# A change to a kernel

A Trainium2 kernel in raw Bass. Each change is traced through the code before it is run; then its result is given, and at the end why.

## The inputs

From the reference program:

~~~python
kernel_name = 'mk_adj_resnorm_d4_adj_r2_63b20f'
~~~

The reference program's inputs, by name, type and shape:

~~~text
x: float32 [64, 128, 128]
adj: float32 [64, 128, 128]
L0_gnn_W: float32 [128, 256]
L0_gnn_b: float32 [128]
L1_gnn_W: float32 [128, 128]
L1_gnn_a: float32 [256]
L2_gnn_weight: float32 [128, 128]
L2_gnn_bias: float32 [128]
L3_gnn_W1: float32 [256, 128]
L3_gnn_b1: float32 [128]
L3_gnn_W2: float32 [128, 128]
L3_gnn_b2: float32 [128]
L3_gnn_gamma: float32 [128]
L3_gnn_beta: float32 [128]
~~~

## The kernel

This version passes the check below. Parts that the changes do not touch are left out, as marked.

~~~python
from contextlib import ExitStack
import concourse.bass as bass
from concourse import mybir
F32 = mybir.dt.float32
BF16 = mybir.dt.bfloat16
ALU = mybir.AluOpType
ACT = mybir.ActivationFunctionType
AX = mybir.AxisListType
EPS = 1e-5
SLOPE = 0.2
def graph_layers_kernel(nc, x, adj, w0, b0, w1, a1, w2, b2, e_w1, e_b1, e_w2, e_b2, e_gamma, e_beta, out):
    GRAPHS, N, D = x.shape
    P = 128
    assert N == P and D == P
    G = 4
    GROUPS = GRAPHS // G
    GW = G * P
    J = 16
    CHUNKS = P // J
    BANK = 4
    BANKS = J // BANK
    PIECE = 8
    PIECES = P // PIECE
    PER = J // PIECE
    WIDE = 8
    REDUCE_AT = 10
    INVERT_AT = 12
    WEIGH_AT = 14
    HR = 4
    AHEAD = 2
    with ExitStack() as ctx:
        def sb(name, shape, dt=F32):
            return ctx.enter_context(nc.sbuf_tensor(name, shape, dt))
        def sem(name):
            return ctx.enter_context(nc.semaphore(name))
# ... lines 36 to 43 left out
        w1_sb = sb("w1_sb", [P, P])
        a1B = sb("a1B", [P, 2 * P])
        u = sb("u", [P, 2])
        u_dstB = sb("u_dstB", [P, P])
        w2_sb = sb("w2_sb", [P, P])
        b2B = sb("b2B", [P, P])
        e_w1_sb = sb("e_w1_sb", [P, 2, P])
# ... lines 51 to 58 left out
        mean_c = sb("mean_c", [P, 2])
        eps_c = sb("eps_c", [P, 1])
        half_c = sb("half_c", [P, G])
        xq = sb("xq", [P, G, P])
        adjq = sb("adjq", [P, G, P])
        xT = sb("xT", [P, G, P])
        proj = sb("proj", [P, G, P])
        y0 = sb("y0", [P, G, P])
        x1T = sb("x1T", [P, G, P])
        h1 = sb("h1", [P, G, P])
        att = sb("att", [P, G, P])
# ... lines 70 to 79 left out
        rdeg = sb("rdeg", [P, G])
        dis = sb("dis", [P, GRAPHS])
        dtmp = sb("dtmp", [P, 3, G])
        src = sb("src", [P, G])
        soft = sb("soft", [P, 5, G])
        lnst = [sb(f"lnst{k}", [P, G, 6]) for k in range(3)]
        lnmv = [sb(f"lnmv{k}", [P, G, 2]) for k in range(3)]
        lnve = [sb(f"lnve{k}", [P, G]) for k in range(3)]
        lnrs = [sb(f"lnrs{k}", [P, G]) for k in range(3)]
        hid = sb("hid", [P, HR, PIECE, P])
        sq = sb("sq", [P, 2, WIDE, P])
        junk = sb("junk", [P, J - WIDE, P])
        ss = sb("ss", [P, 2, J])
# ... lines 93 to 101 left out
        psum = ctx.enter_context(nc.psum_tensor("psum", [P, 8, 512], F32))
        bank = [psum[:, k, :] for k in range(8)]
        def z_of(c, m, n=1):
            at = (c % 2) * J + m
            return psum[:, :, :].rearrange("p k n -> p (k n)")[:, at * P:(at + n) * P]
        def graphs_of(k):
            return bank[k][:, :].rearrange("p (g n) -> p g n", g=G)
        def per_graph(t):
            return t[:, :].unsqueeze(2).to_broadcast([P, G, P])
# ... lines 111 to 120 left out
        s_xte = sem("xT_ready")
# ... lines 122 to 124 left out
        s_d0 = sem("vector_L0_step")
        s_rs = [sem(f"rsqrt_ready{k}") for k in range(3)]
        s_ve = [sem(f"variance_ready{k}") for k in range(3)]
# ... lines 128 to 133 left out
        s_x1e = sem("x1T_ready")
        s_h = sem("h_and_scores_in_psum")
        s_he = sem("h_ready")
        s_src = sem("src_score_ready")
        s_d1 = sem("vector_L1_step")
        s_nm = sem("scores_ready")
        s_ex = sem("exp_ready")
        s_att = sem("attention_ready")
        s_at = sem("attention_T_in_psum")
# ... lines 143 to 147 left out
        s_x2k = sem("x2_kept")
        s_x2t = sem("x2T_in_psum")
        s_x2e = sem("x2T_ready")
        s_tr = sem("adjT_in_psum")
        s_tre = sem("adjT_ready")
        s_su = sem("support_in_psum")
        s_sue = sem("support_ready")
        s_xb = sem("x2_plus_bias_ready")
        s_cv = sem("convolved_in_psum")
        s_d2 = sem("vector_L2_step")
# ... lines 158 to 160 left out
        s_ab = sem("a_and_b_in_psum")
        s_abe = sem("a_and_b_ready")
        s_x3b = sem("residual_ready")
        s_bt = sem("beta_times_degree")
        s_pre = sem("sums_ready")
        s_hid = sem("hidden_ready")
        s_z = sem("z_bank_ready")
# ... lines 168 to 179 left out
        s_out = sem("result_stored")
        def cols(t, q):
            return t[:, bass.ds(q * G, G), :]
        block = ctx.enter_context(nc.Block())
        @block.sync
        def _(sp):
            def row(ap):
                return ap.rearrange("(a n) -> a n", a=1).to_broadcast([P, ap.shape[0]])
            for dst, s in ((w0_sb[:, :], w0), (w1_sb[:, :], w1), (w2_sb[:, :], w2),
                           (e_w1_sb[:, :, :], e_w1.rearrange("(t h) k -> h t k", t=2)),
                           (e_w2_sb[:, :], e_w2), (e_b1_sb[:, :], e_b1.rearrange("(k a) -> k a", a=1)),
                           (a1B[:, :], row(a1)), (b2B[:, :], row(b2)), (gammaB[:, :], row(e_gamma)),
                           (betaB[:, :], row(e_beta)), (rowB[:, 0, :], row(b0)), (rowB[:, 1, :], row(e_b2))):
                sp.dma_start(dst, s).then_inc(s_w, 16)
            def group(t, q):
                return t[bass.ds(q * G, G), :, :].rearrange("g n d -> n g d")
            def kept(q):
                sp.wait_ge(s_all, q * 32)
                sp.dma_start(cols(x_all, q), group(x, q)).then_inc(s_all, 16)
                sp.dma_start(cols(adj_all, q), group(adj, q)).then_inc(s_all, 16)
            def for_l0(q):
                sp.wait_ge(s_xq, q * 16)
                sp.wait_ge(s_xt, q)
                sp.dma_start(xq[:, :, :], group(x, q)).then_inc(s_xq, 16)
                sp.wait_ge(s_aq, q * 16)
                sp.wait_ge(s_ag, q)
                sp.dma_start(adjq[:, :, :], group(adj, q)).then_inc(s_aq, 16)
            def for_l2(q):
                sp.wait_ge(s_r, q * 16)
                sp.wait_ge(s_tr, q)
                sp.dma_start(adjr[:, :, :], group(adj, q)).then_inc(s_r, 16)
            for_l0(0)
            kept(0)
            kept(1)
            for_l0(1)
            for_l2(0)
            with sp.Fori(2, GROUPS) as q:
                kept(q)
                for_l0(q)
                for_l2(q - 1)
            for_l2(GROUPS - 1)
            with sp.Fori(0, GRAPHS) as b:
                sp.wait_ge(s_res, b + 1)
                sp.dma_start(out[bass.ds(b, 1), :, :].rearrange("g n d -> n g d"),
                             x_all[:, bass.ds(b, 1), :]).then_inc(s_out, 16)
            sp.wait_ge(s_out, 16 * GRAPHS)
        @block.tensor
        def _(pe):
            def transposes(k, source):
                for g in range(G):
                    last = nc.tensor.transpose(bank[k][:, g * P:(g + 1) * P], source[:, g, :], ident[:, :])
                return last
            pe.wait_ge(s_w, 16 * 12)
            pe.wait_ge(s_cst, 1)
            nc.tensor.transpose(bank[0][:, 0:P], w0_sb[:, 0:P], ident[:, :])
            nc.tensor.transpose(bank[0][:, P:2 * P], w0_sb[:, P:2 * P], ident[:, :]).then_inc(s_wT, 1)
            pe.wait_ge(s_wready, 1)
            def l0_transpose(q):
                pe.wait_ge(s_xq, (q + 1) * 16)
                pe.wait_ge(s_x1e, q)
                transposes(0, xq).then_inc(s_xt, 1)
            def l0_project(q):
                pe.wait_ge(s_xte, q + 1)
                pe.wait_ge(s_ve[0], q)
                nc.tensor.matmul(bank[1][:, :], ones16[:, :], bias16[:, 0, :, :], start=True, stop=False,
                                 skip_group_check=True)
                for g in range(G):
                    nc.tensor.matmul(bank[1][:, g * P:(g + 1) * P], xT[:, g, :], w0T[:, 0, :],
                                     start=False, stop=(g == G - 1), skip_group_check=True)
                for g in range(G):
                    last = nc.tensor.matmul(bank[2][:, g * P:(g + 1) * P], xT[:, g, :], w0T[:, 1, :],
                                            start=True, stop=True)
                last.then_inc(s_xp, 1)
            def l0_aggregate(q):
                pe.wait_ge(s_aq, (q + 1) * 16)
                pe.wait_ge(s_pe, q + 1)
                for g in range(G):
                    last = nc.tensor.matmul(bank[2][:, g * P:(g + 1) * P], adjq[:, g, :], proj[:, g, :],
                                            start=True, stop=True)
                last.then_inc(s_ag, 1)
            def l0_x1T(q):
                pe.wait_ge(s_x1, q + 1)
                transposes(0, y0).then_inc(s_x1t, 1)
            def l1_scores(q):
                pe.wait_ge(s_x1e, q + 1)
                pe.wait_ge(s_d1, q)
                for g in range(G):
                    nc.tensor.matmul(bank[3][:, g * P:(g + 1) * P], x1T[:, g, :], w1_sb[:, :], start=True, stop=True)
                pe.wait_ge(s_ate, q)
                nc.tensor.matmul(bank[4][:, :], u_dstB[:, :], x1T[:, :, :], start=True, stop=True)
                pe.wait_ge(s_x2e, q)
                for g in range(G):
                    last = nc.tensor.matmul(bank[5][:, 2 * g:2 * g + 2], x1T[:, g, :], u[:, 0:2],
                                            start=True, stop=True)
                last.then_inc(s_h, 1)
            def l1_transpose(q):
                pe.wait_ge(s_att, q + 1)
                transposes(4, att).then_inc(s_at, 1)
            def l1_attend(q):
                pe.wait_ge(s_ate, q + 1)
                pe.wait_ge(s_he, q + 1)
                for g in range(G):
                    last = nc.tensor.matmul(bank[3][:, g * P:(g + 1) * P], attT[:, g, :], h1[:, g, :],
                                            start=True, stop=True)
                last.then_inc(s_mh, 1)
            def l1_x2T(q):
                pe.wait_ge(s_x2, q + 1)
                transposes(5, y1).then_inc(s_x2t, 1)
            def l2_adjT(q):
                pe.wait_ge(s_r, (q + 1) * 16)
                pe.wait_ge(s_abe, q)
                transposes(6, adjr).then_inc(s_tr, 1)
            def l2_support(q):
                pe.wait_ge(s_x2e, q + 1)
                for g in range(G):
                    last = nc.tensor.matmul(bank[7][:, g * P:(g + 1) * P], x2T[:, g, :], w2_sb[:, :],
                                            start=True, stop=True)
                last.then_inc(s_su, 1)
            def l2_convolve(q):
                pe.wait_ge(s_tre, q + 1)
                pe.wait_ge(s_sue, q + 1)
                for g in range(G):
                    last = nc.tensor.matmul(bank[6][:, g * P:(g + 1) * P], adjT[:, g, :], supp[:, g, :],
                                            start=True, stop=True)
                last.then_inc(s_cv, 1)
            def l2_x3T(q):
                pe.wait_ge(s_x3, q + 1)
                transposes(7, y2).then_inc(s_x3t, 1)
            def l3_inputs(q):
                pe.wait_ge(s_x3e, q + 1)
                nc.tensor.matmul(bank[6][:, :], e_w1_sb[:, 0, :], x3T[:, :, :], start=True, stop=True)
                nc.tensor.matmul(bank[7][:, :], e_w1_sb[:, 1, :], x3T[:, :, :], start=True, stop=True)\
                    .then_inc(s_ab, 1)
            def layers(t, l0, l1, l2):
                if l2: l2_adjT(t - 2)
                if l0: l0_transpose(t)
                if l1: l1_scores(t - 1)
                if l2: l2_support(t - 2)
                if l0: l0_project(t)
                if l2: l2_convolve(t - 2)
                if l1: l1_transpose(t - 1)
                if l0: l0_aggregate(t)
                if l1: l1_attend(t - 1)
                if l2: l2_x3T(t - 2)
                if l2: l3_inputs(t - 2)
                if l0: l0_x1T(t)
                if l1: l1_x2T(t - 1)
            layers(0, True, False, False)
            layers(1, True, True, False)
            layers(2, True, True, True)
            with pe.Fori(3, GROUPS) as t:
                layers(t, True, True, True)
            layers(GROUPS, False, True, True)
            layers(GROUPS + 1, False, False, True)
            pe.wait_ge(s_abe, GROUPS)
            pe.wait_ge(s_ve[0], GROUPS)
            pe.wait_ge(s_d1, GROUPS)
            def edge_graph(b, first):
                for c in range(CHUNKS):
                    for k in range(BANKS):
                        piece = c * PER + k * BANK // PIECE
                        if k * BANK % PIECE == 0:
                            pe.wait_ge(s_hid, b * PIECES + piece + 1)
                        if not (first and c < 2):
                            pe.wait_ge(s_acc, b * P + (c - 2) * J + (k + 1) * BANK)
                        nc.tensor.matmul(z_of(c, k * BANK, BANK), ones16[:, :], bias16[:, 1, :, :],
                                         start=True, stop=False, skip_group_check=True)
                        for m in range(BANK):
                            last = nc.tensor.matmul(z_of(c, k * BANK + m),
                                                    hid[:, piece % HR, (k * BANK + m) % PIECE, :], w2c[:, :],
                                                    start=False, stop=(m == BANK - 1), skip_group_check=True)
                        last.then_inc(s_z, 1)
# ... lines 352 to 355 left out
        def _(act):
            def copy_bank(dst, k):
                return nc.scalar.activation(dst, graphs_of(k), ACT.Copy)
            act.wait_ge(s_wT, 1)
            nc.scalar.activation(w0T[:, :, :], bank[0][:, 0:2 * P].rearrange("p (t n) -> p t n", t=2), ACT.Copy)\
                .then_inc(s_set, 1)
            def l0_xT(q):
                act.wait_ge(s_xt, q + 1)
                act.wait_ge(s_xp, q)
                copy_bank(xT[:, :, :], 0).then_inc(s_xte, 1)
            def l0_proj(q):
                act.wait_ge(s_xp, q + 1)
                act.wait_ge(s_ag, q)
                copy_bank(proj[:, :, :], 2).then_inc(s_pe, 1)
            def l0_x1T(q):
                act.wait_ge(s_x1t, q + 1)
                act.wait_ge(s_h, q)
                copy_bank(x1T[:, :, :], 0).then_inc(s_x1e, 1)
            def l1_h(q):
                act.wait_ge(s_h, q + 1)
                act.wait_ge(s_att, q)
                nc.scalar.activation(src[:, :], bank[5][:, 0:2 * G].rearrange("p (g t) -> p g t", t=2)[:, :, 0],
                                     ACT.Copy).then_inc(s_src, 1)
                act.wait_ge(s_mh, q)
                copy_bank(h1[:, :, :], 3).then_inc(s_he, 1)
            def l1_exp(q):
                act.wait_ge(s_nm, q + 1)
                for g in range(G):
                    last = nc.scalar.activation(att[:, g, :], att[:, g, :], ACT.Exp, bias=soft[:, 1, g:g + 1],
                                                accum_out=soft[:, 2, g:g + 1])
                last.then_inc(s_ex, 1)
            def l1_attT(q):
                act.wait_ge(s_at, q + 1)
                act.wait_ge(s_mh, q)
                copy_bank(attT[:, :, :], 4).then_inc(s_ate, 1)
            def l1_relu(q):
                act.wait_ge(s_mh, q + 1)
                act.wait_ge(s_x2t, q)
                nc.scalar.activation(y1[:, :, :], graphs_of(3), ACT.Relu, scale=1.0 - SLOPE).then_inc(s_rl, 1)
            def l1_x2T(q):
                act.wait_ge(s_x2t, q + 1)
                act.wait_ge(s_su, q)
                copy_bank(x2T[:, :, :], 5).then_inc(s_x2e, 1)
            def l2_adjT(q):
                act.wait_ge(s_tr, q + 1)
                act.wait_ge(s_cv, q)
                copy_bank(adjT[:, :, :], 6).then_inc(s_tre, 1)
            def l2_support(q):
                act.wait_ge(s_su, q + 1)
                act.wait_ge(s_dis, q + 1)
                act.wait_ge(s_d2, 2 * q)
                for g in range(G):
                    last = nc.scalar.activation(supp[:, g, :], bank[7][:, g * P:(g + 1) * P], ACT.Copy,
                                                scale=dis[:, bass.ds(q * G + g, 1)])
                last.then_inc(s_sue, 1)
            def l2_x3T(q):
                act.wait_ge(s_x3t, q + 1)
                act.wait_ge(s_ab, q)
                copy_bank(x3T[:, :, :], 7).then_inc(s_x3e, 1)
            def l3_inputs(q):
                act.wait_ge(s_ab, q + 1)
                nc.scalar.activation(cols(aT_all, q), graphs_of(6), ACT.Identity, bias=e_b1_sb[:, 0:1])
                copy_bank(cols(bT_all, q), 7).then_inc(s_abe, 1)
            def layers(t, l0, l1, l2):
                if l2: l2_adjT(t - 2)
                if l0: l0_xT(t)
                if l1: l1_h(t - 1)
                if l2: l2_support(t - 2)
                if l0: l0_proj(t)
                if l1: l1_exp(t - 1)
                if l1: l1_attT(t - 1)
                if l1: l1_relu(t - 1)
                if l2: l2_x3T(t - 2)
                if l2: l3_inputs(t - 2)
                if l0: l0_x1T(t)
                if l1: l1_x2T(t - 1)
            layers(0, True, False, False)
            layers(1, True, True, False)
            layers(2, True, True, True)
            with act.Fori(3, GROUPS) as t:
                layers(t, True, True, True)
            layers(GROUPS, False, True, True)
            layers(GROUPS + 1, False, False, True)
            def relu(n, h):
                act.wait_ge(s_pre, n + 1)
                nc.scalar.activation(hid[:, h % HR, :, :], hid[:, h % HR, :, :], ACT.Relu).then_inc(s_hid, 1)
            SPLIT = 8
            def squares(g, c, part):
# ... lines 444 to 461 left out
            def finish_deviation(b):
                act.wait_ge(s_fin, 3 * b + 3)
                nc.scalar.activation(fsd[:, 0:1], fmv[:, 1:2], ACT.Sqrt, bias=eps_c[:, 0:1]).then_inc(s_fsd, 1)
            def edge_graph(b, first, last):
                for c in range(CHUNKS):
                    g = b * CHUNKS + c
                    for part in range(PER):
                        squares(g, c, part)
                        h = c * PER + part + AHEAD
                        if not (last and h >= PIECES):
                            relu(b * PIECES + h, h)
                    deviation(g, c)
                    if c == 5 and not first:
                        finish_deviation(b - 1)
# ... lines 476 to 483 left out
        def _(pool):
# ... lines 485 to 490 left out
            nc.gpsimd.affine_select(out=ident[:, :], in_=ident[:, :], compare_op=ALU.not_equal, fill=1.0,
                                    base=0, pattern=[[-1, P]], channel_multiplier=1).then_inc(s_cst, 1)
            def rsqrt(k, q):
                pool.wait_ge(s_ve[k], q + 1)
                nc.gpsimd.tensor_tensor(lnrs[k][:, :], lnve[k][:, :], half_c[:, :], ALU.pow).then_inc(s_rs[k], 1)
            def degree(q):
                pool.wait_ge(s_ds, q + 1)
                nc.gpsimd.tensor_tensor(dtmp[:, 2, :], dtmp[:, 1, :], half_c[:, :], ALU.pow).then_inc(s_dp, 1)
            def l1_residual(q):
                pool.wait_ge(s_rl, q + 1)
                pool.wait_ge(s_x1k, q + 1)
                nc.gpsimd.tensor_tensor(y1[:, :, :], y1[:, :, :], cols(x_all, q), ALU.add).then_inc(s_xr, 1)
            def l2_bias(q):
                pool.wait_ge(s_x2k, q + 1)
                pool.wait_ge(s_d2, 2 * q)
                nc.gpsimd.tensor_tensor(x2b[:, :, :], cols(x_all, q),
                                        b2B[:, :].unsqueeze(1).to_broadcast([P, G, P]), ALU.add).then_inc(s_xb, 1)
            pool.wait_ge(s_wready, 1)
            def layers(t, l0, l1, l2):
                if l2: l2_bias(t - 2)
                if l0: degree(t)
                if l1: l1_residual(t - 1)
                if l2: rsqrt(2, t - 2)
                if l0: rsqrt(0, t)
                if l1: rsqrt(1, t - 1)
            layers(0, True, False, False)
            layers(1, True, True, False)
            layers(2, True, True, True)
            with pool.Fori(3, GROUPS) as t:
                layers(t, True, True, True)
            layers(GROUPS, False, True, True)
            layers(GROUPS + 1, False, False, True)
            def sums(b, h, first):
                if not (first and h < HR):
                    pool.wait_ge(s_z, (b * PIECES + h - HR + 1) * (PIECE // BANK))
                nc.gpsimd.tensor_tensor(hid[:, h % HR, :, :],
                                        aT_all[:, bass.ds(b, 1), :].to_broadcast([P, PIECE, P]),
                                        bT_all[:, bass.ds(b, 1), h * PIECE:(h + 1) * PIECE]
                                        .rearrange("p g j -> p (g j)").unsqueeze(2).to_broadcast([P, PIECE, P]),
                                        ALU.add).then_inc(s_pre, 1)
            def scale(b):
                pool.wait_ge(s_fin, 3 * b + 1)
                nc.gpsimd.tensor_tensor(fin[:, 1, :], fin[:, 0, :], gammaB[:, :], ALU.mult).then_inc(s_gam, 1)
                pool.wait_ge(s_gam, 2 * b + 1)
                nc.gpsimd.tensor_tensor(fin[:, 2, :], fin[:, 1, :],
                                        x_all[:, bass.ds(b, 1), :].rearrange("p g n -> p (g n)"), ALU.add)\
                    .then_inc(s_gam, 1)
            def halve(g, c):
                slot = c % 2
                pool.wait_ge(s_sq, g + 1)
                nc.gpsimd.tensor_tensor(sq[:, slot, :, 0:P // 2], sq[:, slot, :, 0:P // 2], sq[:, slot, :, P // 2:P],
                                        ALU.add).then_inc(s_half, 1)
            SCALE_AT = 6
# ... lines 544 to 559 left out
        def _(dve):
            steps = [0]
            s_v = sem("vector_setup")
            def step(ins):
                steps[0] += 1
                ins.then_inc(s_v, 1)
                dve.wait_ge(s_v, steps[0])
            dve.wait_ge(s_w, 16 * 12)
            dve.wait_ge(s_cst, 1)
            step(nc.vector.memset(carrier[:, :], 0.0))
            for t in range(2):
                step(nc.vector.tensor_tensor_reduce(junk[:, 0, :], w1_sb[:, :], a1B[:, t * P:(t + 1) * P], 1.0, 0.0,
                                                    ALU.mult, ALU.add, u[:, t:t + 1]))
            step(nc.vector.tensor_copy(u_dstB[:, :], u[:, 1:2].to_broadcast([P, P])))
            step(nc.vector.tensor_reduce(mean_c[:, 0:1], e_w2_sb[:, :], AX.X, ALU.add))
            step(nc.vector.tensor_reduce(mean_c[:, 1:2], rowB[:, 1, :], AX.X, ALU.add))
            step(nc.vector.tensor_scalar(mean_c[:, :], mean_c[:, :], 1.0 / P, None, ALU.mult))
# ... lines 577 to 600 left out
            def wait_apart(s, count):
                dve.wait_ge(s, count)
                nc.vector.tensor_copy(carrier[:, 1:2], carrier[:, 0:1])
# ... lines 604 to 610 left out
            def l0_degree(q):
                dve.wait_ge(s_all, (q + 1) * 32)
                d = deg[:, bass.ds(q * G, G)]
                nc.vector.tensor_reduce(d, cols(adj_all, q), AX.X, ALU.add).then_inc(s_dg, 1)
                dve.wait_ge(s_dg, 3 * q + 1)
                nc.vector.tensor_scalar(dtmp[:, 0, :], d, 1.0, 0.0, ALU.add, ALU.is_equal).then_inc(s_dg, 1)
                nc.vector.reciprocal(rdeg[:, :], d)
                dve.wait_ge(s_dg, 3 * q + 2)
                nc.vector.scalar_tensor_tensor(out=dtmp[:, 1, :], in0=d, scalar=1.0, in1=dtmp[:, 0, :],
                                               op0=ALU.add, op1=ALU.add).then_inc(s_ds, 1)
                nc.vector.tensor_scalar(dtmp[:, 0, :], dtmp[:, 0, :], -1.0, 1.0, ALU.mult, ALU.add)\
                    .then_inc(s_dg, 1)
            s_dg = sem("degree_step")
            def l0_dis(q):
                dve.wait_ge(s_dp, q + 1)
                dve.wait_ge(s_dg, 3 * q + 3)
                nc.vector.tensor_tensor(dis[:, bass.ds(q * G, G)], dtmp[:, 2, :], dtmp[:, 0, :], ALU.mult)\
                    .then_inc(s_dis, 1)
            def l0_sum(q):
                dve.wait_ge(s_ag, q + 1)
                dve.wait_ge(s_x1t, q)
                nc.vector.tensor_tensor(y0[:, :, :], graphs_of(2), per_graph(rdeg), ALU.mult).then_inc(s_d0, 1)
                dve.wait_ge(s_d0, 3 * q + 1)
                nc.vector.tensor_tensor(y0[:, :, :], graphs_of(1), y0[:, :, :], ALU.add).then_inc(s_d0, 1)
                dve.wait_ge(s_d0, 3 * q + 2)
                nc.vector.scalar_tensor_tensor(out=y0[:, :, :], in0=y0[:, :, :], scalar=0.0, in1=cols(x_all, q),
                                               op0=ALU.max, op1=ALU.add).then_inc(s_d0, 1)
                dve.wait_ge(s_d0, 3 * q + 3)
                norm_stats(0, y0, q)
            def l0_norm(q):
                normalise(0, y0, q, s_x1)
                wait_apart(s_x1, q + 1)
                nc.vector.tensor_copy(cols(x_all, q), y0[:, :, :]).then_inc(s_x1k, 1)
            def l1_scores(q):
                dve.wait_ge(s_h, q + 1)
                dve.wait_ge(s_src, q + 1)
                dve.wait_ge(s_at, q)
                nc.vector.tensor_reduce(soft[:, 0, :], graphs_of(4), AX.X, ALU.max).then_inc(s_sf, 1)
                nc.vector.tensor_tensor(att[:, :, :], graphs_of(4), per_graph(src), ALU.add).then_inc(s_sf, 1)
                dve.wait_ge(s_sf, 4 * q + 1)
                nc.vector.scalar_tensor_tensor(out=soft[:, 3, :], in0=src[:, :], scalar=-1.0, in1=soft[:, 0, :],
                                               op0=ALU.mult, op1=ALU.subtract).then_inc(s_sf, 1)
                dve.wait_ge(s_sf, 4 * q + 3)
                nc.vector.scalar_tensor_tensor(out=soft[:, 1, :], in0=soft[:, 3, :], scalar=SLOPE, in1=soft[:, 3, :],
                                               op0=ALU.mult, op1=ALU.min).then_inc(s_sf, 1)
                dve.wait_ge(s_sf, 4 * q + 4)
                nc.vector.scalar_tensor_tensor(out=att[:, :, :], in0=att[:, :, :], scalar=SLOPE, in1=att[:, :, :],
                                               op0=ALU.mult, op1=ALU.max).then_inc(s_nm, 1)
            s_sf = sem("softmax_step")
            s_rd = sem("denominator_inverted")
            def l1_attention(q):
                dve.wait_ge(s_ex, q + 1)
                nc.vector.reciprocal(soft[:, 4, :], soft[:, 2, :]).then_inc(s_rd, 1)
                dve.wait_ge(s_rd, q + 1)
                for g in range(G):
                    last = nc.vector.scalar_tensor_tensor(
                        out=att[:, g, :], in0=att[:, g, :], scalar=soft[:, 4, g:g + 1],
                        in1=adj_all[:, bass.ds(q * G + g, 1), :].rearrange("p g n -> p (g n)"),
                        op0=ALU.mult, op1=ALU.add)
                last.then_inc(s_att, 1)
            def l1_sum(q):
                dve.wait_ge(s_xr, q + 1)
                nc.vector.scalar_tensor_tensor(out=y1[:, :, :], in0=graphs_of(3), scalar=SLOPE, in1=y1[:, :, :],
                                               op0=ALU.mult, op1=ALU.add).then_inc(s_d1, 1)
                dve.wait_ge(s_d1, q + 1)
                norm_stats(1, y1, q)
            def l1_norm(q):
                normalise(1, y1, q, s_x2)
                wait_apart(s_x2, q + 1)
                nc.vector.tensor_copy(cols(x_all, q), y1[:, :, :]).then_inc(s_x2k, 1)
            def l2_sum(q):
                dve.wait_ge(s_cv, q + 1)
                dve.wait_ge(s_x3t, q)
                dve.wait_ge(s_x3b, q)
                nc.vector.tensor_tensor(y2[:, :, :], graphs_of(6), supp[:, :, :], ALU.add).then_inc(s_d2, 1)
                dve.wait_ge(s_d2, 2 * q + 1)
                dve.wait_ge(s_xb, q + 1)
                for g in range(G):
                    last = nc.vector.scalar_tensor_tensor(out=y2[:, g, :], in0=y2[:, g, :],
                                                          scalar=dis[:, bass.ds(q * G + g, 1)], in1=x2b[:, g, :],
                                                          op0=ALU.mult, op1=ALU.add)
                last.then_inc(s_d2, 1)
                dve.wait_ge(s_d2, 2 * q + 2)
                norm_stats(2, y2, q)
            def l2_norm(q):
                normalise(2, y2, q, s_x3)
                dve.wait_ge(s_x3, q + 1)
                for g in range(G):
                    last = nc.vector.scalar_tensor_tensor(
                        out=x_all[:, bass.ds(q * G + g, 1), :].rearrange("p g n -> p (g n)"), in0=betaB[:, :],
                        scalar=deg[:, bass.ds(q * G + g, 1)], in1=y2[:, g, :], op0=ALU.mult, op1=ALU.add)
                last.then_inc(s_x3b, 1)
            def layers(t, l0, l1, l2):
                if l0: l0_degree(t)
                if l1: l1_scores(t - 1)
                if l0: l0_dis(t)
                if l1: l1_attention(t - 1)
                if l2: l2_sum(t - 2)
                if l0: l0_sum(t)
                if l2: l2_norm(t - 2)
                if l1: l1_sum(t - 1)
                if l0: l0_norm(t)
                if l1: l1_norm(t - 1)
            layers(0, True, False, False)
            layers(1, True, True, False)
            layers(2, True, True, True)
            with dve.Fori(3, GROUPS) as t:
                layers(t, True, True, True)
            layers(GROUPS, False, True, True)
            layers(GROUPS + 1, False, False, True)
            def reduce(g, c):
                slot = c % 2
                dve.wait_ge(s_half, g + 1)
                nc.vector.tensor_reduce(ss[:, slot, 0:WIDE], sq[:, slot, :, 0:P // 2], AX.X, ALU.add).then_inc(s_red, 1)
            def finish(b, k):
                if k == 0:
                    dve.wait_ge(s_acc, (b + 1) * P)
                    nc.vector.tensor_tensor(fin[:, 0, :], acc[:, 0, :], acc[:, 1, :], ALU.add).then_inc(s_fin, 1)
                if k == 1:
                    dve.wait_ge(s_gam, 2 * b + 2)
# ... lines 731 to 742 left out
            FINISH = {0: 0, 3: 1, 4: 2, 6: 3, 7: 4}
            def invert(g, c):
                slot = c % 2
                dve.wait_ge(s_sd, g + 1)
                nc.vector.reciprocal(rs[:, slot, :], sd[:, slot, :]).then_inc(s_inv, 1)
# ... lines 748 to 753 left out
            def edge_graph(b, first, last):
                for c in range(CHUNKS):
                    g = b * CHUNKS + c
                    slot = c % 2
                    if c in FINISH and not first:
                        finish(b - 1, FINISH[c])
                    dve.wait_ge(s_wk, g + 1)
                    for m in range(J):
                        a = acc[:, m % 2, :]
                        if m == REDUCE_AT and not (last and c == CHUNKS - 1):
                            reduce(g + 1, c + 1)
                        if c == 0 and m == 0 and not first:
                            dve.wait_ge(s_fin, 3 * b - 2)
                        if c == 0 and m < 2:
                            nc.vector.tensor_scalar(a, z_of(c, m), wt[:, slot, m:m + 1], None, ALU.mult)\
                                .then_inc(s_acc, 1)
                        else:
                            dve.wait_ge(s_acc, b * P + c * J + m - 1)
                            nc.vector.scalar_tensor_tensor(out=a, in0=z_of(c, m), scalar=wt[:, slot, m:m + 1], in1=a,
                                                           op0=ALU.mult, op1=ALU.add).then_inc(s_acc, 1)
                        if m == INVERT_AT and not (last and c == CHUNKS - 1):
                            invert(g + 1, c + 1)
                        if m == WEIGH_AT and not (last and c == CHUNKS - 1):
                            weigh(g + 1, b + (c + 1) // CHUNKS, (c + 1) % CHUNKS)
# ... lines 778 to 786 left out
_INS = ['x', 'adj', 'L0_gnn_W', 'L0_gnn_b', 'L1_gnn_W', 'L1_gnn_a', 'L2_gnn_weight', 'L2_gnn_bias', 'L3_gnn_W1',
        'L3_gnn_b1', 'L3_gnn_W2', 'L3_gnn_b2', 'L3_gnn_gamma', 'L3_gnn_beta']
_OUTS = [((64, 128, 128), 'float32')]
def kernel(**inputs):
# ... lines 791 to 796 left out
    for name in _INS:
        a = _np.ascontiguousarray(inputs[name])
        arrays[f"in_{name}_dram"] = a
        args.append(nc.dram_tensor(f"in_{name}_dram", a.shape, _mybir.dt.from_np(a.dtype), kind="ExternalInput").ap())
    for i, (shape, dtype) in enumerate(_OUTS):
        dt = _mybir.dt.from_np(_np.dtype(dtype))
        args.append(nc.dram_tensor(f"out_{i}_dram", shape, dt, kind="ExternalOutput").ap())
# ... lines 804 to 807 left out
~~~

## The check

Each version is built for the chip and then run in the instruction-level simulator with its race detector on. The run must end, and the outputs must be finite and agree with the reference within bounds. A version can fail by a data race, a semaphore race, a deadlock, NaN or inf, wrong values, a read of memory that it has not written, or a refusal by the build. The simulator fills memory that was never written with NaN and refuses most reads of bytes that still belong to an earlier tile.

## Change 1, to the kernel above

~~~diff
--- before.py
+++ after.py
@@ -44,7 +44,7 @@
         w1_sb = sb("w1_sb", [P, P])
         a1B = sb("a1B", [P, 2 * P])
         u = sb("u", [P, 2])
-        u_dstB = sb("u_dstB", [P, P])
+        uB = sb("uB", [P, 2, P])
         w2_sb = sb("w2_sb", [P, P])
         b2B = sb("b2B", [P, P])
         e_w1_sb = sb("e_w1_sb", [P, 2, P])
@@ -59,9 +59,10 @@
         mean_c = sb("mean_c", [P, 2])
         eps_c = sb("eps_c", [P, 1])
         half_c = sb("half_c", [P, G])
+        hid = sb("hid", [P, HR, PIECE, P])
         xq = sb("xq", [P, G, P])
         adjq = sb("adjq", [P, G, P])
-        xT = sb("xT", [P, G, P])
+        xT = hid[:, 0, 0:G, :]
         proj = sb("proj", [P, G, P])
         y0 = sb("y0", [P, G, P])
         x1T = sb("x1T", [P, G, P])
@@ -80,13 +81,11 @@
         rdeg = sb("rdeg", [P, G])
         dis = sb("dis", [P, GRAPHS])
         dtmp = sb("dtmp", [P, 3, G])
-        src = sb("src", [P, G])
-        soft = sb("soft", [P, 5, G])
+        soft = sb("soft", [P, 4, G])
         lnst = [sb(f"lnst{k}", [P, G, 6]) for k in range(3)]
         lnmv = [sb(f"lnmv{k}", [P, G, 2]) for k in range(3)]
         lnve = [sb(f"lnve{k}", [P, G]) for k in range(3)]
         lnrs = [sb(f"lnrs{k}", [P, G]) for k in range(3)]
-        hid = sb("hid", [P, HR, PIECE, P])
         sq = sb("sq", [P, 2, WIDE, P])
         junk = sb("junk", [P, J - WIDE, P])
         ss = sb("ss", [P, 2, J])
@@ -134,9 +133,9 @@
         s_x1e = sem("x1T_ready")
         s_h = sem("h_and_scores_in_psum")
         s_he = sem("h_ready")
-        s_src = sem("src_score_ready")
+        s_sc = sem("scores_copied")
+        s_lk = sem("leaky_scores_ready")
         s_d1 = sem("vector_L1_step")
-        s_nm = sem("scores_ready")
         s_ex = sem("exp_ready")
         s_att = sem("attention_ready")
         s_at = sem("attention_T_in_psum")
@@ -161,7 +160,6 @@
         s_ab = sem("a_and_b_in_psum")
         s_abe = sem("a_and_b_ready")
         s_x3b = sem("residual_ready")
-        s_bt = sem("beta_times_degree")
         s_pre = sem("sums_ready")
         s_hid = sem("hidden_ready")
         s_z = sem("z_bank_ready")
@@ -180,6 +178,19 @@
         s_out = sem("result_stored")
         def cols(t, q):
             return t[:, bass.ds(q * G, G), :]
+        def free(engine, s, count):
+            if not isinstance(count, int) or count > 0:
+                engine.wait_ge(s, count)
+        def upto(count):
+            return min(count, GROUPS) if isinstance(count, int) else count
+        LAGS = 5
+        def run_layers(engine, steps):
+            for t in range(LAGS + 1):
+                steps(t, [0 <= t - lag < GROUPS for lag in range(LAGS + 1)])
+            with engine.Fori(LAGS + 1, GROUPS) as t:
+                steps(t, [True] * (LAGS + 1))
+            for t in range(GROUPS, GROUPS + LAGS):
+                steps(t, [0 <= t - lag < GROUPS for lag in range(LAGS + 1)])
         block = ctx.enter_context(nc.Block())
         @block.sync
         def _(sp):
@@ -208,16 +219,16 @@
                 sp.wait_ge(s_r, q * 16)
                 sp.wait_ge(s_tr, q)
                 sp.dma_start(adjr[:, :, :], group(adj, q)).then_inc(s_r, 16)
-            for_l0(0)
-            kept(0)
-            kept(1)
-            for_l0(1)
+            for q in range(4):
+                for_l0(q)
+                kept(q)
             for_l2(0)
-            with sp.Fori(2, GROUPS) as q:
+            with sp.Fori(4, GROUPS) as q:
                 kept(q)
                 for_l0(q)
-                for_l2(q - 1)
-            for_l2(GROUPS - 1)
+                for_l2(q - 3)
+            for q in range(GROUPS - 3, GROUPS):
+                for_l2(q)
             with sp.Fori(0, GRAPHS) as b:
                 sp.wait_ge(s_res, b + 1)
                 sp.dma_start(out[bass.ds(b, 1), :, :].rearrange("g n d -> n g d"),
@@ -236,11 +247,11 @@
             pe.wait_ge(s_wready, 1)
             def l0_transpose(q):
                 pe.wait_ge(s_xq, (q + 1) * 16)
-                pe.wait_ge(s_x1e, q)
+                free(pe, s_x1e, q - 1)
                 transposes(0, xq).then_inc(s_xt, 1)
             def l0_project(q):
                 pe.wait_ge(s_xte, q + 1)
-                pe.wait_ge(s_ve[0], q)
+                free(pe, s_d0, 3 * q - 1)
                 nc.tensor.matmul(bank[1][:, :], ones16[:, :], bias16[:, 0, :, :], start=True, stop=False,
                                  skip_group_check=True)
                 for g in range(G):
@@ -259,18 +270,19 @@
                 last.then_inc(s_ag, 1)
             def l0_x1T(q):
                 pe.wait_ge(s_x1, q + 1)
+                pe.wait_ge(s_xte, upto(q + 2))
                 transposes(0, y0).then_inc(s_x1t, 1)
             def l1_scores(q):
                 pe.wait_ge(s_x1e, q + 1)
-                pe.wait_ge(s_d1, q)
-                for g in range(G):
-                    nc.tensor.matmul(bank[3][:, g * P:(g + 1) * P], x1T[:, g, :], w1_sb[:, :], start=True, stop=True)
+                free(pe, s_x2e, q - 1)
+                for g in range(G):
+                    nc.tensor.matmul(bank[5][:, g * P:(g + 1) * P], x1T[:, g, :], w1_sb[:, :], start=True, stop=True)
                 pe.wait_ge(s_ate, q)
-                nc.tensor.matmul(bank[4][:, :], u_dstB[:, :], x1T[:, :, :], start=True, stop=True)
-                pe.wait_ge(s_x2e, q)
-                for g in range(G):
-                    last = nc.tensor.matmul(bank[5][:, 2 * g:2 * g + 2], x1T[:, g, :], u[:, 0:2],
-                                            start=True, stop=True)
+                nc.tensor.matmul(bank[4][:, :], uB[:, 1, :], x1T[:, :, :], start=True, stop=False,
+                                 skip_group_check=True)
+                for g in range(G):
+                    last = nc.tensor.matmul(bank[4][:, g * P:(g + 1) * P], x1T[:, g, :], uB[:, 0, :],
+                                            start=False, stop=(g == G - 1), skip_group_check=True)
                 last.then_inc(s_h, 1)
             def l1_transpose(q):
                 pe.wait_ge(s_att, q + 1)
@@ -278,19 +290,22 @@
             def l1_attend(q):
                 pe.wait_ge(s_ate, q + 1)
                 pe.wait_ge(s_he, q + 1)
+                free(pe, s_d1, q)
                 for g in range(G):
                     last = nc.tensor.matmul(bank[3][:, g * P:(g + 1) * P], attT[:, g, :], h1[:, g, :],
                                             start=True, stop=True)
                 last.then_inc(s_mh, 1)
             def l1_x2T(q):
                 pe.wait_ge(s_x2, q + 1)
+                pe.wait_ge(s_he, upto(q + 2))
                 transposes(5, y1).then_inc(s_x2t, 1)
             def l2_adjT(q):
                 pe.wait_ge(s_r, (q + 1) * 16)
-                pe.wait_ge(s_abe, q)
+                free(pe, s_d2, 2 * q - 1)
                 transposes(6, adjr).then_inc(s_tr, 1)
             def l2_support(q):
                 pe.wait_ge(s_x2e, q + 1)
+                free(pe, s_abe, q - 1)
                 for g in range(G):
                     last = nc.tensor.matmul(bank[7][:, g * P:(g + 1) * P], x2T[:, g, :], w2_sb[:, :],
                                             start=True, stop=True)
@@ -298,42 +313,37 @@
             def l2_convolve(q):
                 pe.wait_ge(s_tre, q + 1)
                 pe.wait_ge(s_sue, q + 1)
+                free(pe, s_abe, q)
                 for g in range(G):
                     last = nc.tensor.matmul(bank[6][:, g * P:(g + 1) * P], adjT[:, g, :], supp[:, g, :],
                                             start=True, stop=True)
                 last.then_inc(s_cv, 1)
             def l2_x3T(q):
                 pe.wait_ge(s_x3, q + 1)
+                pe.wait_ge(s_sue, upto(q + 2))
                 transposes(7, y2).then_inc(s_x3t, 1)
             def l3_inputs(q):
                 pe.wait_ge(s_x3e, q + 1)
+                pe.wait_ge(s_tre, upto(q + 2))
                 nc.tensor.matmul(bank[6][:, :], e_w1_sb[:, 0, :], x3T[:, :, :], start=True, stop=True)
                 nc.tensor.matmul(bank[7][:, :], e_w1_sb[:, 1, :], x3T[:, :, :], start=True, stop=True)\
                     .then_inc(s_ab, 1)
-            def layers(t, l0, l1, l2):
-                if l2: l2_adjT(t - 2)
-                if l0: l0_transpose(t)
-                if l1: l1_scores(t - 1)
-                if l2: l2_support(t - 2)
-                if l0: l0_project(t)
-                if l2: l2_convolve(t - 2)
-                if l1: l1_transpose(t - 1)
-                if l0: l0_aggregate(t)
-                if l1: l1_attend(t - 1)
-                if l2: l2_x3T(t - 2)
-                if l2: l3_inputs(t - 2)
-                if l0: l0_x1T(t)
-                if l1: l1_x2T(t - 1)
-            layers(0, True, False, False)
-            layers(1, True, True, False)
-            layers(2, True, True, True)
-            with pe.Fori(3, GROUPS) as t:
-                layers(t, True, True, True)
-            layers(GROUPS, False, True, True)
-            layers(GROUPS + 1, False, False, True)
+            def layers(t, on):
+                if on[3]: l1_transpose(t - 3)
+                if on[0]: l0_transpose(t)
+                if on[3]: l1_attend(t - 3)
+                if on[4]: l2_adjT(t - 4)
+                if on[4]: l2_support(t - 4)
+                if on[2]: l1_scores(t - 2)
+                if on[5]: l2_x3T(t - 5)
+                if on[0]: l0_project(t)
+                if on[5]: l3_inputs(t - 5)
+                if on[1]: l0_x1T(t - 1)
+                if on[0]: l0_aggregate(t)
+                if on[3]: l1_x2T(t - 3)
+                if on[4]: l2_convolve(t - 4)
+            run_layers(pe, layers)
             pe.wait_ge(s_abe, GROUPS)
-            pe.wait_ge(s_ve[0], GROUPS)
-            pe.wait_ge(s_d1, GROUPS)
             def edge_graph(b, first):
                 for c in range(CHUNKS):
                     for k in range(BANKS):
@@ -373,13 +383,13 @@
                 copy_bank(x1T[:, :, :], 0).then_inc(s_x1e, 1)
             def l1_h(q):
                 act.wait_ge(s_h, q + 1)
-                act.wait_ge(s_att, q)
-                nc.scalar.activation(src[:, :], bank[5][:, 0:2 * G].rearrange("p (g t) -> p g t", t=2)[:, :, 0],
-                                     ACT.Copy).then_inc(s_src, 1)
                 act.wait_ge(s_mh, q)
-                copy_bank(h1[:, :, :], 3).then_inc(s_he, 1)
+                copy_bank(h1[:, :, :], 5).then_inc(s_he, 1)
+            def l1_scores(q):
+                act.wait_ge(s_at, q)
+                copy_bank(att[:, :, :], 4).then_inc(s_sc, 1)
             def l1_exp(q):
-                act.wait_ge(s_nm, q + 1)
+                act.wait_ge(s_lk, q + 1)
                 for g in range(G):
                     last = nc.scalar.activation(att[:, g, :], att[:, g, :], ACT.Exp, bias=soft[:, 1, g:g + 1],
                                                 accum_out=soft[:, 2, g:g + 1])
@@ -391,6 +401,7 @@
             def l1_relu(q):
                 act.wait_ge(s_mh, q + 1)
                 act.wait_ge(s_x2t, q)
+                act.wait_ge(s_x2k, q)
                 nc.scalar.activation(y1[:, :, :], graphs_of(3), ACT.Relu, scale=1.0 - SLOPE).then_inc(s_rl, 1)
             def l1_x2T(q):
                 act.wait_ge(s_x2t, q + 1)
@@ -403,7 +414,7 @@
             def l2_support(q):
                 act.wait_ge(s_su, q + 1)
                 act.wait_ge(s_dis, q + 1)
-                act.wait_ge(s_d2, 2 * q)
+                free(act, s_d2, 2 * q - 1)
                 for g in range(G):
                     last = nc.scalar.activation(supp[:, g, :], bank[7][:, g * P:(g + 1) * P], ACT.Copy,
                                                 scale=dis[:, bass.ds(q * G + g, 1)])
@@ -416,26 +427,21 @@
                 act.wait_ge(s_ab, q + 1)
                 nc.scalar.activation(cols(aT_all, q), graphs_of(6), ACT.Identity, bias=e_b1_sb[:, 0:1])
                 copy_bank(cols(bT_all, q), 7).then_inc(s_abe, 1)
-            def layers(t, l0, l1, l2):
-                if l2: l2_adjT(t - 2)
-                if l0: l0_xT(t)
-                if l1: l1_h(t - 1)
-                if l2: l2_support(t - 2)
-                if l0: l0_proj(t)
-                if l1: l1_exp(t - 1)
-                if l1: l1_attT(t - 1)
-                if l1: l1_relu(t - 1)
-                if l2: l2_x3T(t - 2)
-                if l2: l3_inputs(t - 2)
-                if l0: l0_x1T(t)
-                if l1: l1_x2T(t - 1)
-            layers(0, True, False, False)
-            layers(1, True, True, False)
-            layers(2, True, True, True)
-            with act.Fori(3, GROUPS) as t:
-                layers(t, True, True, True)
-            layers(GROUPS, False, True, True)
-            layers(GROUPS + 1, False, False, True)
+            def layers(t, on):
+                if on[3]: l1_attT(t - 3)
+                if on[0]: l0_xT(t)
+                if on[3]: l1_relu(t - 3)
+                if on[4]: l2_adjT(t - 4)
+                if on[4]: l2_support(t - 4)
+                if on[2]: l1_h(t - 2)
+                if on[2]: l1_scores(t - 2)
+                if on[5]: l2_x3T(t - 5)
+                if on[0]: l0_proj(t)
+                if on[2]: l1_exp(t - 2)
+                if on[5]: l3_inputs(t - 5)
+                if on[1]: l0_x1T(t - 1)
+                if on[3]: l1_x2T(t - 3)
+            run_layers(act, layers)
             def relu(n, h):
                 act.wait_ge(s_pre, n + 1)
                 nc.scalar.activation(hid[:, h % HR, :, :], hid[:, h % HR, :, :], ACT.Relu).then_inc(s_hid, 1)
@@ -506,20 +512,14 @@
                 nc.gpsimd.tensor_tensor(x2b[:, :, :], cols(x_all, q),
                                         b2B[:, :].unsqueeze(1).to_broadcast([P, G, P]), ALU.add).then_inc(s_xb, 1)
             pool.wait_ge(s_wready, 1)
-            def layers(t, l0, l1, l2):
-                if l2: l2_bias(t - 2)
-                if l0: degree(t)
-                if l1: l1_residual(t - 1)
-                if l2: rsqrt(2, t - 2)
-                if l0: rsqrt(0, t)
-                if l1: rsqrt(1, t - 1)
-            layers(0, True, False, False)
-            layers(1, True, True, False)
-            layers(2, True, True, True)
-            with pool.Fori(3, GROUPS) as t:
-                layers(t, True, True, True)
-            layers(GROUPS, False, True, True)
-            layers(GROUPS + 1, False, False, True)
+            def layers(t, on):
+                if on[5]: rsqrt(2, t - 5)
+                if on[3]: l1_residual(t - 3)
+                if on[1]: rsqrt(0, t - 1)
+                if on[3]: rsqrt(1, t - 3)
+                if on[4]: l2_bias(t - 4)
+                if on[0]: degree(t)
+            run_layers(pool, layers)
             def sums(b, h, first):
                 if not (first and h < HR):
                     pool.wait_ge(s_z, (b * PIECES + h - HR + 1) * (PIECE // BANK))
@@ -570,7 +570,7 @@
             for t in range(2):
                 step(nc.vector.tensor_tensor_reduce(junk[:, 0, :], w1_sb[:, :], a1B[:, t * P:(t + 1) * P], 1.0, 0.0,
                                                     ALU.mult, ALU.add, u[:, t:t + 1]))
-            step(nc.vector.tensor_copy(u_dstB[:, :], u[:, 1:2].to_broadcast([P, P])))
+            step(nc.vector.tensor_copy(uB[:, :, :], u[:, :].unsqueeze(2).to_broadcast([P, 2, P])))
             step(nc.vector.tensor_reduce(mean_c[:, 0:1], e_w2_sb[:, :], AX.X, ALU.add))
             step(nc.vector.tensor_reduce(mean_c[:, 1:2], rowB[:, 1, :], AX.X, ALU.add))
             step(nc.vector.tensor_scalar(mean_c[:, :], mean_c[:, :], 1.0 / P, None, ALU.mult))
@@ -642,29 +642,22 @@
                 wait_apart(s_x1, q + 1)
                 nc.vector.tensor_copy(cols(x_all, q), y0[:, :, :]).then_inc(s_x1k, 1)
             def l1_scores(q):
-                dve.wait_ge(s_h, q + 1)
-                dve.wait_ge(s_src, q + 1)
-                dve.wait_ge(s_at, q)
-                nc.vector.tensor_reduce(soft[:, 0, :], graphs_of(4), AX.X, ALU.max).then_inc(s_sf, 1)
-                nc.vector.tensor_tensor(att[:, :, :], graphs_of(4), per_graph(src), ALU.add).then_inc(s_sf, 1)
-                dve.wait_ge(s_sf, 4 * q + 1)
-                nc.vector.scalar_tensor_tensor(out=soft[:, 3, :], in0=src[:, :], scalar=-1.0, in1=soft[:, 0, :],
-                                               op0=ALU.mult, op1=ALU.subtract).then_inc(s_sf, 1)
-                dve.wait_ge(s_sf, 4 * q + 3)
-                nc.vector.scalar_tensor_tensor(out=soft[:, 1, :], in0=soft[:, 3, :], scalar=SLOPE, in1=soft[:, 3, :],
-                                               op0=ALU.mult, op1=ALU.min).then_inc(s_sf, 1)
-                dve.wait_ge(s_sf, 4 * q + 4)
-                nc.vector.scalar_tensor_tensor(out=att[:, :, :], in0=att[:, :, :], scalar=SLOPE, in1=att[:, :, :],
-                                               op0=ALU.mult, op1=ALU.max).then_inc(s_nm, 1)
+                dve.wait_ge(s_sc, q + 1)
+                nc.vector.tensor_reduce(soft[:, 0, :], graphs_of(4), AX.X, ALU.max, negate=True).then_inc(s_sf, 1)
+                nc.vector.scalar_tensor_tensor(out=att[:, :, :], in0=graphs_of(4), scalar=SLOPE, in1=att[:, :, :],
+                                               op0=ALU.mult, op1=ALU.max)
+                dve.wait_ge(s_sf, q + 1)
+                nc.vector.scalar_tensor_tensor(out=soft[:, 1, :], in0=soft[:, 0, :], scalar=SLOPE, in1=soft[:, 0, :],
+                                               op0=ALU.mult, op1=ALU.min).then_inc(s_lk, 1)
             s_sf = sem("softmax_step")
             s_rd = sem("denominator_inverted")
             def l1_attention(q):
                 dve.wait_ge(s_ex, q + 1)
-                nc.vector.reciprocal(soft[:, 4, :], soft[:, 2, :]).then_inc(s_rd, 1)
+                nc.vector.reciprocal(soft[:, 3, :], soft[:, 2, :]).then_inc(s_rd, 1)
                 dve.wait_ge(s_rd, q + 1)
                 for g in range(G):
                     last = nc.vector.scalar_tensor_tensor(
-                        out=att[:, g, :], in0=att[:, g, :], scalar=soft[:, 4, g:g + 1],
+                        out=att[:, g, :], in0=att[:, g, :], scalar=soft[:, 3, g:g + 1],
                         in1=adj_all[:, bass.ds(q * G + g, 1), :].rearrange("p g n -> p (g n)"),
                         op0=ALU.mult, op1=ALU.add)
                 last.then_inc(s_att, 1)
@@ -700,24 +693,18 @@
                         out=x_all[:, bass.ds(q * G + g, 1), :].rearrange("p g n -> p (g n)"), in0=betaB[:, :],
                         scalar=deg[:, bass.ds(q * G + g, 1)], in1=y2[:, g, :], op0=ALU.mult, op1=ALU.add)
                 last.then_inc(s_x3b, 1)
-            def layers(t, l0, l1, l2):
-                if l0: l0_degree(t)
-                if l1: l1_scores(t - 1)
-                if l0: l0_dis(t)
-                if l1: l1_attention(t - 1)
-                if l2: l2_sum(t - 2)
-                if l0: l0_sum(t)
-                if l2: l2_norm(t - 2)
-                if l1: l1_sum(t - 1)
-                if l0: l0_norm(t)
-                if l1: l1_norm(t - 1)
-            layers(0, True, False, False)
-            layers(1, True, True, False)
-            layers(2, True, True, True)
-            with dve.Fori(3, GROUPS) as t:
-                layers(t, True, True, True)
-            layers(GROUPS, False, True, True)
-            layers(GROUPS + 1, False, False, True)
+            def layers(t, on):
+                if on[5]: l2_sum(t - 5)
+                if on[1]: l0_dis(t - 1)
+                if on[1]: l0_sum(t - 1)
+                if on[5]: l2_norm(t - 5)
+                if on[3]: l1_sum(t - 3)
+                if on[2]: l1_scores(t - 2)
+                if on[1]: l0_norm(t - 1)
+                if on[3]: l1_norm(t - 3)
+                if on[2]: l1_attention(t - 2)
+                if on[0]: l0_degree(t)
+            run_layers(dve, layers)
             def reduce(g, c):
                 slot = c % 2
                 dve.wait_ge(s_half, g + 1)
~~~

### Trace

1. The diff, hunk by hunk.
- `u_dstB` becomes `uB` [P,2,P].
- `hid` is allocated earlier; `xT` becomes the alias `hid[:, 0, 0:G, :]`.
- `src` goes; `soft` shrinks to 4 rows.
- `s_src`, `s_nm`, `s_bt` go; `s_sc`, `s_lk` come.
- New helpers `free`, `upto`, `run_layers` (lags 0 to 5, GROUPS = 64/4 = 16, `Fori(6, 16)`).
- SP: prologue of 4 groups, `for_l2` lags by 3.
- PE: new waits throughout; h goes to bank 5; both score terms accumulate in bank 4; new order; two end waits dropped.
- ACT: `l1_h` copies bank 5; new `l1_scores` copies bank 4 to `att`; `l1_relu` gains `s_x2k`; `l2_support` waits `2q-1`; new order.
- Pool: new order.
- DVE: `uB` fill; `l1_scores` rewritten; `soft` row 3; new order.

2. Left out: `norm_stats`, `normalise` and the first Pool edge-phase calls. Nothing is assumed about them beyond the semaphores passed to them.

3. SP counts. `s_all` reaches 32 per `kept`, 16 groups in all. `for_l2` covers 0, then 1..12, then 13..15. Does SP block PE? SP `for_l0(3)` waits `s_ag>=3` (PE t=2); PE first needs `s_r` at t=4, and `for_l2(0)` follows `kept(3)`. In the loop `for_l2(q-3)` waits `s_tr>=q-3`, posted by `l2_adjT(q-4)` at PE step q, which itself needs only `for_l2(q-4)`. DVE `l0_degree(t)` needs `kept(t)`, which at q>=4 precedes `for_l0(q)`. No cycle forms here.

4. Bank 0 and bank 1. `l0_transpose(t)` overwrites what ACT `l0_x1T(t-2)` read: `s_x1e >= t-1` closes it. `l0_x1T(q)` follows the ACT read of xT(q+1): `s_xte >= q+2`, capped at 16 in the Python tail (q=15 at t=16). `l0_project(q)` waits `s_d0 >= 3q-1`: for q=1 that is 2, the increment on the bank-1 read of `l0_sum(0)`, which also follows its bank-2 read. `l0_sum(t-1)` runs in DVE step t, before anything that needs PE's `l0_project(t)`.

5. Bank 5. PE `l1_scores(q)` at t=q+2 overwrites the x2T of group q-2 (written at t=q+1): `s_x2e >= q-1` closes it. The h(q-1) read by ACT precedes that read in ACT's chain, and `l1_x2T` waits `s_he >= q+2`. For q=12 at t=15 in the register loop the count is 14, reachable. For q=0, `free` skips -1.

6. Bank 4 accumulation. One `start=True` matmul writes the whole bank with the dst term, then four `start=False` matmuls add the src term on their own columns. All bits are set by the first write, so they add. `x1T[:, g, :]` as stationary and `uB[:, 0, :]` as moving gives out[i,j] = src_i. `uB` is filled during DVE setup with `step`. The write waits `s_ate >= q`, the ACT read of attT(q-1). PE `l1_transpose(q)` waits `s_att >= q+1`, posted after DVE's bank-4 reads through `s_lk`, `s_ex`. ACT reads bank 4 in `l1_scores`, DVE reads it only after `s_sc`; two engines do not overlap on the bank.

7. ACT `l1_scores(q)` has no `s_h` wait of its own. It directly follows `l1_h(q)`, whose `act.wait_ge(s_h, q + 1)` stands earlier in the same stream; `s_h` sits on the last bank-4 matmul. The write to `att` waits `s_at >= q`, the PE read of att(q-1), which followed DVE's write via `s_att`. Closed by those two lines.

8. Arithmetic. `soft[:,0]` = -max s. min(0.2·(-m), -m) = -max(0.2m, m) = -leaky(m). `att` = max(0.2s, s). The exp bias is therefore right. The instruction has one PSUM input and one SBUF input, which is legal.

9. The `att` write in DVE `l1_scores`. `scalar_tensor_tensor(out=att, in0=graphs_of(4), ..., in1=att)` now carries no increment. The wait `dve.wait_ge(s_sf, q + 1)` covers the reduce only. `s_lk` rides on the following small instruction that writes `soft[:, 1, :]`. ACT `l1_exp` waits `s_lk >= q+1` and then reads and writes `att`. Does completion of the later DVE instruction imply the earlier write has landed? Before the change `s_nm` sat on the `att` write itself. The Trainium skill, PSUM page, calls the VectorE queue strict FIFO, and its VectorE page says the next op does not start until the pipe empties but warns that this is no visibility fence for the next op. The same pattern exists in printed loops (`last.then_inc(s_att, 1)` over four DVE writes, `rdeg` without an increment). The increment fires at completion of the later instruction, a full op after the write, and the page states one intervening DVE op removes staleness. This leans towards closed, with residual risk.

10. `rdeg` and `dtmp`. DVE order per step: `l0_dis(t-1)`, `l0_sum(t-1)`, ..., `l0_degree(t)`. `rdeg` (group t-1) is read in `l0_sum` before `l0_degree(t)` rewrites it, with `s_d0` waits between. `dtmp[:,1]` rewrite follows Pool's read through `s_dp` in `l0_dis`. Pool `degree(t)` rewrites `dtmp[:,2]` after `s_ds`, posted after `l0_dis(t-1)`. Deadlock? DVE step t starts `l0_dis(t-1)` needing Pool's step t-1 end, which needs DVE step t-1 end. No cycle.

11. y0, y1, supp. `l0_sum(q)` waits `s_x1t >= q`. ACT `l1_relu(q)` waits `s_x2t`, `s_x2k >= q`, covering the PE and DVE reads of y1. `supp` rewrite waits `s_d2 >= 2q-1`, the first `l2_sum(q-1)` instruction, which itself followed `s_cv`. Pool `l2_bias` keeps `2q`. Bank 3: `l1_attend` waits `s_d1 >= q`.

12. Banks 6 and 7. PE step t: `l2_adjT(t-4)` after `s_d2 >= 2q-1`; the convolve(q-1) before it waited `s_abe >= q-1`, so ACT's bank-6 read is done. `l3_inputs(t-5)` waits `s_tre >= q+2`. `l2_convolve(t-4)` waits `s_abe >= q`, ACT's `l3_inputs(t-5)` of the same step. Bank 7: support waits `s_abe >= q-1`, x3T waits `s_sue >= q+2`, `l3_inputs` waits `s_x3e`. At q=15 (t=20) `upto` gives 16, and bank 6's DVE read is ordered through `s_x3`.

13. The alias xT/hid. Pool `sums(0, h<4, first)` has no wait and writes `hid[:, 0]`. The last xT accesses are ACT write and PE `l0_project(15)` at t=15. Pool's `rsqrt(0, 15)` at t=16 waits `s_ve[0] >= 16`, behind `l0_sum(15)`, `s_ag >= 16`, which follows `l0_project(15)` on PE in matmul order. Closed. `sums` also reads `aT_all`, `bT_all` of graph 0, written by ACT `l3_inputs(0)`. Pool's later waits reach it: `rsqrt(2, 15)` follows `s_cv >= 16`, behind `s_abe >= 15`.

14. Dropped PE end waits. `s_abe >= 16` lies behind `s_x3e`, `s_x3`, DVE step 20, later than `l0_sum(15)` and `l1_sum(15)`. Banks 0 to 5 are free.

15. Cycle check within a step: PE `l2_adjT` needs DVE's first instruction; PE `l2_x3T` needs `l2_norm`, which needs Pool `rsqrt(2)`, first in Pool's step; DVE `l1_sum` needs Pool residual and ACT relu, both early; DVE `l1_scores` needs ACT `l1_scores`, before `l2_x3T`; PE `l0_x1T` needs `l0_norm`, all of whose inputs come earlier. The chain advances.

16. Weighing. No certain fault was found. The riskiest new access is ACT's `l1_exp` on `att`, ordered only by `.then_inc(s_lk, 1)` on the next DVE instruction; next is the `hid` alias, closed by Pool's `s_ve[0]` wait. The forecast is a pass, with a data race as the alternative.

Verdict before the run: it passes the check (chance of passing: 62 in 100).

### Result

The version passed the check.

## Why change 1 passed

A near version failed with a data race:

~~~text
PsumBankConflict: PSUM bank conflict (core 0): DVE READ(psum) and the earlier Activation READ(psum) both use PSUM bank 4, partitions 0-31, and nothing orders them: the earlier instruction is Activation instruction #9 and engine DVE is only synchronized with Activation instructions through #6.
Prior Instruction I-1365 : ACT Activation wait:S[attention_T_in_psum]>=0 out=[dt.float32@att_set:[[512, 128], [1, 512]]] in=[dt.float32@psum_set+2048:[[4096, 128], [1, 512]], 0, 1, 0] func=ActivationFunctionType.Copy  update:S[scores_copied]++1
[cut]
~~~

From that version to this one:

~~~diff
--- before.py
+++ after.py
@@ -643,7 +643,6 @@
                 nc.vector.tensor_copy(cols(x_all, q), y0[:, :, :]).then_inc(s_x1k, 1)
             def l1_scores(q):
-                dve.wait_ge(s_h, q + 1)
+                dve.wait_ge(s_sc, q + 1)
                 nc.vector.tensor_reduce(soft[:, 0, :], graphs_of(4), AX.X, ALU.max, negate=True).then_inc(s_sf, 1)
-                dve.wait_ge(s_sc, q + 1)
                 nc.vector.scalar_tensor_tensor(out=att[:, :, :], in0=graphs_of(4), scalar=SLOPE, in1=att[:, :, :],
                                                op0=ALU.mult, op1=ALU.max)
~~~

The change gives the scores in PSUM bank 4 two readers per group. ACT's new `l1_scores` copies it with `copy_bank(att[:, :, :], 4).then_inc(s_sc, 1)`, and DVE's `l1_scores` reads `graphs_of(4)` twice, in the reduce and in the leaky step. The deciding rule comes from the Trainium skill, page PSUM — Partial Sum Buffer: two engines on one bank and quadrant at once collide, reads against reads included. The line that keeps it right is `dve.wait_ge(s_sc, q + 1)`, placed before both DVE reads.

In the near version the reduce waited only on `s_h`. That orders it after the matmuls, but ACT's copy is released by the same `s_h`, through `l1_h`. The message names that copy as the prior instruction: I-1365, which waits on `attention_T_in_psum` >= 0, writes `att`, reads PSUM at element 2048 (4 × 512, bank 4) and increments `scores_copied`. The DVE side is cut off. The code identifies it as the reduce, the only DVE bank-4 read ahead of the `s_sc` wait there. Counting the `w0T` copy as #1, ACT's #9 is `l1_scores(0)` and #6 is `l0_x1T(0)`, the last ACT instruction that `s_h >= 1` lies behind. Message and page agree.

Dropping the `s_h` wait loses nothing: ACT waits on `s_h >= q + 1` before the copy, so `s_sc` implies the matmuls finished. The later overwrite by `l1_transpose` waits on `s_att`, which follows `s_lk` and `s_ex`. Behaviour on the chip: not run.

The trace in hindsight. Step 6 decided it: "DVE reads it only after `s_sc`", the very wait whose position the near version changed. Step 7 supplied ACT's order after the matmuls. On recount, one clause is false: step 3 says `l2_adjT(q-4)` needs only `for_l2(q-4)`, but it also has `free(pe, s_d2, 2 * q - 1)` and stands behind `l0_transpose(q)`, which needs the `xq` load of `for_l0(q)`. SP issues that load before `for_l2(q - 3)`, so the conclusion of no cycle holds. The other steps hold. Step 9's doubt, `s_lk` riding on the instruction after the `att` write, is settled for the simulator only; the chip is not run, and the skill sentence cited there concerns a same-engine read, not an ACT reader. Steps 12 to 15 rest partly on left-out lines: `norm_stats` and `normalise` post `s_ve` and `s_x3`, and step 13 takes the first `sums` calls from unprinted code.

To carry over. When a change adds a second engine that reads the same PSUM bank and quadrant, check that something orders the two readers, such as a semaphore from one reader, directly or through a chain of waits, before the other reader's first access there. A shared wait on the producing matmul releases both readers together and does not order them.
